# A change to a kernel

A Trainium2 kernel in raw Bass. Each change is traced through the code before it is run; then its result is given, and at the end why.

## The inputs

From the reference program:

~~~python
kernel_name = 'mk_prb_d1_jaxref_r8_d39e0a'
_drawn_inputs = setup_inputs
def setup_inputs(seed: int=0):
    np.random.seed(seed)
    _w = jnp.asarray
    def _L0_attn_setup():
        import jax, jax.numpy as jnp
        import numpy as np
        NUM_BUCKETS = 63
        def _rp_bucket(N):
            rel = jnp.arange(N)[None, :] - jnp.arange(N)[:, None]
            half = NUM_BUCKETS // 2
            return (jnp.clip(rel, -half, half) + half).astype(jnp.int32)
        key = jax.random.key(seed)
        ks = jax.random.split(key, 7)
        B, N, C, H = (4, 128, 128, 16)
        hd = C // H
        g = lambda k, shp, sc: jax.random.normal(k, shp, jnp.float32) * sc
        return {'x': g(ks[0], (B, N, C), 1.0), 'w_qkv': g(ks[1], (3 * C, C), C ** (-0.5)), 'w_proj': g(ks[2], (C, C), C ** (-0.5)), 'b_proj': jnp.zeros((C,), jnp.float32), 'rpe_q_table': g(ks[3], (H, hd, NUM_BUCKETS), 0.02), 'rpe_k_table': g(ks[4], (H, hd, NUM_BUCKETS), 0.02), 'rpe_v_table': g(ks[5], (H, NUM_BUCKETS, hd), 0.02)}
    _L0_attn_in = _L0_attn_setup()
    def _L0_ffn_setup():
        import jax, jax.numpy as jnp
        import numpy as np
        E = 64
        K = 6
        CAP = 64
        ROUTE_SCALE = 1.0
        key = jax.random.key(seed)
        ks = jax.random.split(key, 9)
        B, S, D, I = (2, 128, 128, 88)
        SI = 2 * I
        s = 0.02
        return {'x': jax.random.normal(ks[0], (B, S, D), jnp.float32), 'gate_w': jax.random.normal(ks[1], (E, D), jnp.float32) * s, 'gate_b': jnp.zeros((E,), jnp.float32), 'w1': jax.random.normal(ks[2], (E, I, D), jnp.float32) * s, 'w2': jax.random.normal(ks[3], (E, D, I), jnp.float32) * s, 'w3': jax.random.normal(ks[4], (E, I, D), jnp.float32) * s, 'ws1': jax.random.normal(ks[5], (SI, D), jnp.float32) * s, 'ws2': jax.random.normal(ks[6], (D, SI), jnp.float32) * s, 'ws3': jax.random.normal(ks[7], (SI, D), jnp.float32) * s}
    _L0_ffn_in = _L0_ffn_setup()
    _d = {'L0_attn_x': _L0_attn_in['x'], 'L0_attn_w_qkv': _L0_attn_in['w_qkv'], 'L0_attn_w_proj': _L0_attn_in['w_proj'], 'L0_attn_b_proj': _L0_attn_in['b_proj'], 'L0_attn_rpe_q_table': _L0_attn_in['rpe_q_table'], 'L0_attn_rpe_k_table': _L0_attn_in['rpe_k_table'], 'L0_attn_rpe_v_table': _L0_attn_in['rpe_v_table'], 'L0_ffn_gate_w': _L0_ffn_in['gate_w'], 'L0_ffn_gate_b': _L0_ffn_in['gate_b'], 'L0_ffn_w1': _L0_ffn_in['w1'], 'L0_ffn_w2': _L0_ffn_in['w2'], 'L0_ffn_w3': _L0_ffn_in['w3'], 'L0_ffn_ws1': _L0_ffn_in['ws1'], 'L0_ffn_ws2': _L0_ffn_in['ws2'], 'L0_ffn_ws3': _L0_ffn_in['ws3']}
    _x0 = _d['L0_attn_x']
    _d['L0_attn_x'] = jax.random.normal(jax.random.fold_in(jax.random.key(seed), 1), (4, 1024, 128), dtype=_x0.dtype)
    del _x0
    return _d
def setup_inputs(seed=0):
    import zlib
    import numpy as np
    out = dict(_drawn_inputs(seed))
    spreads = {'L0_attn_b_proj': (0.0, 0.367), 'L0_ffn_gate_b': (0.0, 0.8)}
    factors = {'L0_attn_rpe_q_table': 39.96,
     'L0_attn_rpe_k_table': 64.0,
     'L0_attn_rpe_v_table': 16.493,
     'L0_ffn_gate_w': 8.0,
     'L0_ffn_w1': 8.0,
     'L0_ffn_w2': 8.0,
     'L0_ffn_w3': 8.0,
     'L0_ffn_ws1': 8.0,
     'L0_ffn_ws2': 8.0,
     'L0_ffn_ws3': 8.0}
    for name, (base, spread) in spreads.items():
        noise = np.random.default_rng([zlib.crc32(name.encode()), seed]).standard_normal(out[name].shape)
        drawn = base * np.exp(spread * noise) if base else spread * noise
        out[name] = jnp.asarray(drawn.astype(out[name].dtype))
    for name, factor in factors.items():
        out[name] = (out[name] * factor).astype(out[name].dtype)
    return out
~~~

## The kernel

This version passes the check below. Parts that the changes do not touch are left out, as marked.

~~~python
from contextlib import ExitStack
import concourse.bass as bass
from concourse import mybir
F32 = mybir.dt.float32
BF16 = mybir.dt.bfloat16
I32 = mybir.dt.int32
ALU = mybir.AluOpType
ACT = mybir.ActivationFunctionType
AX = mybir.AxisListType
P = 128
COMBOS = 6
K_PART = [0, 0, 1, 1, 0, 2]
Q_PART = [0, 1, 0, 1, 2, 0]
TILE = 32
WIN = 3 * TILE
SPAN = 6 * TILE
REACH = SPAN + P - 1
VARS = 2
DIST = 4 * TILE - 1
ROW_M = 64
ROW_L = 73
ROW_K = 73
ROWS = 79
FAR = ROWS - ROW_M
LOW = DIST - 1
DROW = 1024 + 128
SLOTS = 16
BLOCK = 1024
PER_HEAD = 1007
EXTRA = 9
START = 58
RAMP = 54
LAG = 6
RING = 5
BIG = 1.0e30
def wait(eng, sem, value):
    if not isinstance(value, int) or value > 0:
        eng.wait_ge(sem, value)
def span(lo, hi, half):
    lo, hi = max(lo, 512 * half), min(hi, 512 * half + 512)
    return (lo, hi) if lo < hi else None
def value_variant(r):
    return 1 if r <= -2 else 0
def value_kind(variant, s):
    if variant == 0:
        return 0
    if variant == 1:
        return 1
    r = {2: -1, 3: 4}.get(variant, variant - 4)
    return None if abs(s - r) <= 1 else (0 if s < r else 1)
def program(nc, x, wqkvg, w_proj, b_proj, rk_far, rq_far, rk_dist, rq_dist, rv_rows, rv_far,
            gate_b, w13, w2, ws1, ws3, ws2, ident_c, tri_c, kconst_c, vmask_c, slot_c, out):
    B, N, C = x.shape
    T = B * N
    NB = T // P
    G = T // 512
    H = 16
    HD = C // H
    HEADS = B * H
    NJ = N // P
    E = gate_b.shape[1]
    I = w13.shape[3]
    QUADS = E // 4
    assert (T // 512) % 2 == 0 and QUADS % 2 == 0
    SC = float(HD) ** -0.5
    CAP = 64
    hm = 30
    LISTS = 25
    ctx = ExitStack()
    with ctx:
        def sb(name, shape, dt=F32):
            return ctx.enter_context(nc.sbuf_tensor(name, shape, dt))
        def sem(name):
            return ctx.enter_context(nc.semaphore(name))
        def dram(name, shape, dt=F32):
            return nc.dram_tensor(name, shape, dt, kind="Internal").ap()
# ... lines 77 to 88 left out
        X = sb("X", [P, NB, C])
        XNA = sb("XNA", [P, NB, C])
        VR = sb("VR", [P, B, NJ, H, HD])
        TV = sb("TV", [P, H, VARS, HD])
        PT = sb("PT", [P, TILE + NJ * N + TILE])
# ... lines 94 to 98 left out
        WT = sb("WT", [P, 3, 2 * N])
# ... lines 100 to 104 left out
        WP = sb("WP", [P, NJ, SPAN])
        TOE = sb("TOE", [P, SPAN, HD])
# ... lines 107 to 113 left out
        ident = sb("ident", [P, P])
# ... lines 115 to 122 left out
        KT = sb("KT", [P, CAP + T // 8])
# ... lines 124 to 129 left out
        LG = LGt[:, :].rearrange("p (a e) -> p a e", e=E)
        def cut(t, at, shape, dt=F32):
            n = 1
            for s in shape[1:]:
                n *= s
            w = n if dt == F32 else n // 2
            a = t[:, at:at + w]
            if dt != F32:
                a = a.bitcast(dt)
            names = " ".join("abcd"[:len(shape) - 1])
            kw = {"abcd"[k]: shape[k + 1] for k in range(len(shape) - 1)}
            return (a.rearrange(f"p ({names}) -> p {names}", **kw) if len(shape) > 2 else a), at + w
        at = 0
        QB = NB // 4
        RB, at = cut(ew2, 0, [P, QB, E])
        RV66, at = cut(ew, 0, [P, QB, E + 2])
        WPf = WP[:, :, :].rearrange("p a b -> p (a b)")
        TOEf = TOE[:, :, :].rearrange("p a b -> p (a b)")
        CF, fz = cut(PT, 0, [P, 512])
        QR, fz = cut(PT, fz, [P, 512])
        KR, CR = WPf[:, 0:512], WPf[:, 512:N]
        QP0, fz = cut(PT, fz, [P, 3, 512], BF16)
        QP = [QP0]
        KP = [cut(TOEf, 0, [P, 3, 512], BF16)[0]]
        CP = [cut(TOEf, 768, [P, 3, 512], BF16)[0]]
# ... lines 155 to 167 left out
        CT = WTf[:, 2 * N:3 * N].rearrange("p (a n) -> p a n", a=2)
        WTb = WTf.bitcast(BF16).rearrange("p (r s j n) -> p r s j n", r=3, s=4, j=NJ)
        at = 0
        HG, at = cut(WTf, at, [P, 2, 512])
        wq_s, at = cut(WTf, at, [P, 3 * C + E])
        ws1_s, at = cut(WTf, at, [P, 2 * I])
        ws3_s, at = cut(WTf, at, [P, 2 * I])
        ws2_s, at = cut(WTf, at, [P, 2, C])
        bp_s, at = cut(WTf, at, [P, C])
        cqk, at = cut(WTf, at, [P, 2, 2 * H])
        st6, at = cut(WTf, at, [P, NB, 6])
        mean, at = cut(WTf, at, [P, NB])
        rstd, at = cut(WTf, at, [P, NB])
        tmpn, at = cut(WTf, at, [P, 2, NB])
        assert at <= 3072
        ygf = yg[:, :]
        at = 0
        gb_s, at = cut(ygf, at, [P, E])
        trib, at = cut(ygf, at, [P, P], BF16)
        rmax, at = cut(ygf, at, [P, NB])
        rsum, at = cut(ygf, at, [P, NB])
        top8, at = cut(ygf, at, [P, NB, 8])
        pcol, at = cut(ygf, at, [P, 1])
# ... lines 191 to 198 left out
        LGf = LGt[:, :]
        W13, W2, XB = [], [], []
        for t13, t2, tx in ((ew, ew2, exb[:, :, :].rearrange("p a c -> p (a c)")),
                            (XNAf[:, 0:2048], XNAf[:, 704:2048], XNAf[:, 1216:2048]),
                            (XNAf[:, 2048:4096], XNAf[:, 2752:4096], XNAf[:, 3264:4096]),
                            (LGf, LGf[:, 704:2048], LGf[:, 1216:2048]),
                            (ygf, WPf[:, 0:4 * C], WPf[:, 4 * C:7 * C])):
            W13.append(t13[:, 0:8 * I].rearrange("p (m w i) -> p m w i", w=2, i=I))
            W2.append(t2[:, 0:4 * C].rearrange("p (m c) -> p m c", c=C))
            XB.append(tx[:, 0:2 * (C + E)].rearrange("p (a c) -> p a c", c=C + E))
        SETS = len(W13)
        assert 8 * I == 704
        XBT = [TOEf[:, 256 * p:256 * p + 256] for p in range(2)]
        EH = [TOEf[0:I, 512 + 256 * p:768 + 256 * p] for p in range(2)]
        EG = [dq_e[0:I, 256 * p:256 * p + 256] for p in range(2)]
        EY = [dq_s[:, 512 * p:512 * p + 256].rearrange("p (a n) -> p a n", n=P) for p in range(2)]
        Y = XNA
        PS = ctx.enter_context(nc.psum_tensor("PS", [P, 8, 512], F32))
        MISC = PS[:, 6:8, :].rearrange("p a b -> p (a b)")
        w_in, x_in, c_in, tabs_in = sem("w_in"), sem("x_in"), sem("c_in"), sem("tabs_in")
        zero_set, zeros_out, acc_zeroed, zcol_set = (
            sem("zero_set"), sem("zeros_out"), sem("acc_zeroed"), sem("zcol_set"))
        psum_zeroed, pads_set = sem("psum_zeroed"), sem("pads_set")
        dve_step, cut_step = sem("dve_step"), sem("cut_step")
        bn_done, max_step, rden_ready = sem("bn_done"), sem("max_step"), sem("rden_ready")
        stats_ready, rstd_ready = sem("stats_ready"), sem("rstd_ready")
# ... lines 225 to 248 left out
        aj_psum, aj_high, aj_copied, aj_mid, aj_parts, aj_out = (
            sem("aj_psum"), sem("aj_high"), sem("aj_copied"), sem("aj_mid"), sem("aj_parts"), sem("aj_out"))
        win_in, toe_in, toe_out = [sem("win_in0"), sem("win_in1")], sem("toe_in"), sem("toe_out")
        y_psum, ym_ready = sem("y_psum"), sem("ym_ready")
        v_ready, pv_done, o_copied, fin_psum, on_ready = (
            sem("v_ready"), sem("pv_done"), sem("o_copied"), sem("fin_psum"), sem("on_ready"))
        ex_T, ex_Tc, ex_h, ex_silu, ex_g, ex_y, ex_yc, ex_out = (
            sem("ex_T"), sem("ex_Tc"), sem("ex_h"),
            sem("ex_silu"), sem("ex_g"), sem("ex_y"), sem("ex_yc"), [sem("ex_out0"), sem("ex_out1")])
        w13_in = [sem(f"w13_in{k}") for k in range(SETS)]
        w2_in = [sem(f"w2_in{k}") for k in range(SETS)]
        xb_in = [sem(f"xb_in{k}") for k in range(SETS)]
        rel_done, paced = sem("rel_done"), sem("paced")
        y_added = sem("y_added")
        pj_T, pj_Tc, pj_y, pj_add, stored = (
            sem("pj_T"), sem("pj_Tc"), sem("pj_y"), sem("pj_add"), sem("stored"))
        def live(h, c):
            return c is None or 0 <= h < HEADS
        def iterations(eng, body):
            for h in range(-4, hm):
                body(0, h, True)
            yield
            for h in range(hm, HEADS + 2):
                body(0, h, True)
        def routing(h):
            q, j = divmod(h + 3, 7)
            return (q, j) if 0 <= q < 4 else (None, None)
        def fresh(h):
            return h % 2 == 0 or h == hm - 1
        def after(g, count, n=1):
            return not isinstance(g, int) or g + n < count
        def projected(h, s):
            n = G // 4
            return {(HEADS, 10): range(0, n), (HEADS + 1, 0): range(n, 2 * n), (HEADS + 1, 8): range(2 * n, 3 * n),
                    (None, None): range(3 * n, G)}.get((h, s), ())
        def load_w13(eng, e):
            k = e % SETS
            eng.dma_start(W13[k].rearrange("p (j a) w i -> p j (a w i)", j=2),
                          w13.rearrange("p (j m) w i -> p j m (w i)", j=2)[:, :, 2 * e:2 * e + 2, :].rearrange("p j a n -> p j (a n)")
                          ).then_inc(w13_in[k], 16)
        def load_w2(eng, e):
            k = e % SETS
            eng.dma_start(W2[k][0:I, :, :].rearrange("p (j a) c -> p j (a c)", j=2),
                          w2.rearrange("i (j m) c -> i j m c", j=2)[:, :, 2 * e:2 * e + 2, :].rearrange("i j a c -> i j (a c)")
                          ).then_inc(w2_in[k], 16)
        def place(h):
            pair, r = divmod(h, 2 * H)
            return 2 * pair + r % 2, r // 2
        def rows(t, offset, pattern):
            return bass.AP(t.tensor, offset, pattern)
        QUERIES = 16 * 4
        KEYS = 16 * 3
        STORES = 16 * (3 + 3 + 4)
        ZEROS = 16 * 3
        ACC_ZEROS = 16 * ((T + P) // (2 * (C + E)))
        ROWS_OUT = 16 * (G + 4)
        block = ctx.enter_context(nc.Block())
        @block.sync
        def _(sp):
            def parts_out(dst, src, part, sem_):
                for n in range(0, COMBOS, 2):
                    a, b = part[n], part[n + 1]
                    s = src[:, a:a + 1, :].ap
                    view = bass.AP(src.tensor, src[:, a:a + 1, :].offset,
                                   [list(s[0]), [(b - a) * src.ap[1][0], 2], list(s[-1])])
                    sp.dma_start(dst[:, n:n + 2, :], view).then_inc(sem_, 16)
# ... lines 315 to 342 left out
            def stores(g, p, k2):
                tok = bass.ds(g * 512, 512)
                sp.wait_ge(q_cut, g + 1)
                parts_out(q_stack[:, :, tok], QP[p], Q_PART, stacks_out[p])
                sp.wait_ge(k_cut, g + 1)
                parts_out(k_stack[:, :, tok], KP[p], K_PART, stacks_out[p])
                sp.wait_ge(c_cut, g + 1)
                for m in range(2):
                    sp.dma_start(q_far[:, 3 * m:3 * m + 3, tok], CP[p][16 * m:16 * m + 16, :, :]).then_inc(stacks_out[p], 16)
                    sp.dma_start(k_far[:, 3 * m:3 * m + 3, tok], CP[p][32 + 16 * m:48 + 16 * m, :, :]).then_inc(stacks_out[p], 16)
# ... lines 353 to 361 left out
            def load_queries(h):
                (b, hh), r = place(h), h % RING
                tok = slice(b * N, b * N + N)
                sp.dma_start(Qs[0:48, r, :], q_stack[hh * HD:hh * HD + HD, :, tok].rearrange("d n t -> (d n) t")).then_inc(stack_in[r], 16)
                sp.dma_start(tab[0:48, r, :, :],
                             tab_stack[hh * HD:hh * HD + HD, :, :, :].rearrange("d n v p -> (d n) v p")).then_inc(stack_in[r], 16)
                sp.dma_start(Qs[ROW_M:ROW_M + 3, r, :], zero_d).then_inc(stack_in[r], 16)
                sp.dma_start(Qs[ROW_M + 6:ROW_M + 12, r, :], q_far[hh, :, tok]).then_inc(stack_in[r], 16)
            def load_keys(h):
                (b, hh), r = place(h), h % RING
                tok = slice(b * N, b * N + N)
                sp.dma_start(Ks[0:48, r, :], k_stack[hh * HD:hh * HD + HD, :, tok].rearrange("d n t -> (d n) t")).then_inc(keys_in[r], 16)
                for m, row in ((0, ROW_M + 3), (1, ROW_M + 12)):
                    sp.dma_start(Ks[row:row + 3, r, :], k_far[hh, 3 * m:3 * m + 3, tok]).then_inc(keys_in[r], 16)
            def load_results(n):
                sp.dma_start(Y[:, 8 * n:8 * n + 8, :], yb_d[n * 1024:(n + 1) * 1024, :].rearrange("(a p) c -> p a c", p=P)).then_inc(y_in[n], 16)
            def shear(p, part):
                return rows(aj_d, (3 * p + part) * P * N + TILE - 1, [[N - 1, TILE], [TILE * N, 4], [1, N]])
# ... lines 380 to 451 left out
            for e in range(QUADS):
                if e + SETS < QUADS:
                    sp.wait_ge(ex_h, e + 1)
                    load_w13(sp, e + SETS)
                    sp.wait_ge(ex_y, e + 1)
                    load_w2(sp, e + SETS)
                sp.wait_ge(ex_yc, e + 1)
                sp.dma_start(yb_d[e * 4 * CAP:(e + 1) * 4 * CAP, :].rearrange("(a p) c -> p a c", p=P), EY[e % 2]
                             ).then_inc(ex_out[e % 2], 16)
            for p in range(2):
                sp.wait_ge(ex_out[p], 16 * (QUADS // 2))
            load_results(0)
            for _ in steps:
                pass
            for r in range(RING):
                sp.wait_ge(stack_in[r], QUERIES * len(range(r, HEADS, RING)))
                sp.wait_ge(keys_in[r], KEYS * len(range(r, HEADS, RING)))
            sp.wait_ge(dq_out, 16 * HEADS)
            ov = out.rearrange("b (j p) c -> p (b j) c", p=P)
            for g in range(G):
# ... lines 472 to 475 left out
        def _(pool):
# ... lines 477 to 488 left out
            def group(g, p, k2):
                def gstep(ins, k):
                    ins.then_inc(cut_step, 1)
                    pool.wait_ge(cut_step, g * 4 + k)
                pool.wait_ge(kf_ready, g + 1)
                gstep(pool.tensor_tensor(KR, KF, KP[p][:, 0, :], ALU.subtract), 1)
                gstep(pool.tensor_tensor(KP[p][:, 1, :], KR, zero_row, ALU.add), 2)
                gstep(pool.tensor_tensor(KR, KR, KP[p][:, 1, :], ALU.subtract), 3)
                pool.tensor_tensor(KP[p][:, 2, :], KR, zero_row, ALU.add).then_inc(k_cut, 1)
                pool.wait_ge(c_half, g + 1)
                gstep(pool.tensor_tensor(CR[0:64, :], CR[0:64, :], CP[p][0:64, 1, :], ALU.subtract), 4)
                pool.tensor_tensor(CP[p][0:64, 2, :], CR[0:64, :], zero_row[0:64, :], ALU.add).then_inc(c_cut, 1)
            for g in range(G):
                group(g, g % 2, g // 2)
            def dispatch(e):
                k = e % SETS
                for a in range(2):
                    n = 2 * e + a
                    pool.indirect_dma_start(
                        out=XB[k][:, a, :], out_offset=None, in_=xn_d,
                        in_offset=bass.IndirectOffsetOnAxis(ap=tok_i[:, 0, n:n + 1], axis=0),
                        bounds_check=T - 1, oob_is_err=False,
                    ).then_inc(xb_in[k], 16)
            def combine(n, half):
                pool.wait_ge(y_in[n // 8], 16)
                wait(pool, acc_added, 16 * (2 * n + half))
                pool.indirect_dma_start(
                    out=acc_d, out_offset=bass.IndirectOffsetOnAxis(ap=tok_i[:, 1 + half, n:n + 1], axis=0),
                    in_=Y[:, n, :], in_offset=None, bounds_check=T + P - 1, oob_is_err=True, compute_op=ALU.add,
                ).then_inc(acc_added, 16)
            def window(h, part):
                pool.wait_ge(s2_read, SLOTS * h + 8 * part + 8)
                if part == 0:
                    wait(pool, y_psum, h)
                base = PT[:, 4 * part * (N + P):4 * part * (N + P) + SPAN]
                src = rows(base, base.offset, [list(base.ap[0]), [N + P, 4], [1, SPAN]])
                pool.tensor_copy(WP[:, 4 * part:4 * part + 4, :], src).then_inc(win_in[part], 1)
# ... lines 526 to 564 left out
            for e in range(QUADS - SETS):
                pool.wait_ge(ex_yc, e + 1)
                dispatch(e + SETS)
            pool.wait_ge(ex_yc, QUADS)
            for _ in steps:
                pass
        @block.tensor
        def _(pe):
            def mm(o, l, r, start=True, stop=True):
                return pe.matmul(o, l, r, start=start, stop=stop, skip_group_check=True)
            def pause(count):
                for _ in range(count):
                    pe.sem_inc(paced, 1)
# ... lines 578 to 580 left out
            def transposes(g):
                pe.wait_ge(xn_ready, g + 1)
                wait(pe, z_added, g - 1)
                for q in range(4):
                    ins = pe.transpose(PS[:, 0, q * P:(q + 1) * P], XNA[:, 4 * g + q, :], ident[:, :])
                ins.then_inc(xt_psum, 1)
            def shared_out(g):
                pe.wait_ge(sh_ready, 2 * g + 2)
                for q in range(4):
                    for a in range(2):
                        ins = mm(PS[:, 0, q * P:(q + 1) * P], HG[0:I, a, q * P:(q + 1) * P], ws2_s[0:I, a, :],
                                 start=q == 0 and a == 0, stop=a == 1)
                ins.then_inc(z_psum, 1)
            def group(g, p, k2):
                XTp = XT[:, p, :]
                pe.wait_ge(xt_ready, g + 1)
                wait(pe, cf_ready, g)
                mm(PS[:, 1, :], wq_s[:, 0:C], XTp).then_inc(qk_psum, 1)
                wait(pe, vg_copied, g)
                for q in range(4):
# ... lines 601 to 603 left out
                if not isinstance(g, int) or g > 0:
                    shared_out(g - 1)
                mm(PS[:, 2, :], wq_s[:, C:2 * C], XTp).then_inc(qk_psum, 1)
                mm(PS[0:I, 5, :], ws1_s[:, 0:I], XTp)
                mm(PS[0:I, 6, :], ws3_s[:, 0:I], XTp).then_inc(sh_psum, 1)
                mm(PS[0:I, 7, :], ws1_s[:, I:2 * I], XTp)
                pe.wait_ge(kf_ready, g + 1)
                mm(PS[0:I, 2, :], ws3_s[:, I:2 * I], XTp).then_inc(sh_psum, 1)
                if after(g, G):
                    transposes(g + 1)
                pe.wait_ge(qf_ready, g + 1)
                mm(PS[0:32, 1, :], cqk[:, 0, :], QF)
                mm(PS[32:64, 1, :], cqk[:, 1, :], KF).then_inc(c_psum, 1)
            transposes(0)
            pe.wait_ge(w_in, 16 * 13)
# ... lines 619 to 628 left out
            def keys_by_expert(q):
                pe.wait_ge(key_ready, q + 1)
                for a in range(4):
                    ins = pe.transpose(PS[:, 7, a * P:(a + 1) * P], RB[:, 2 * a:2 * a + 2, :].rearrange("p a e -> p (a e)"), ident[:, :])
                ins.then_inc(key_psum, 1)
            def lists_by_slot():
                pe.wait_ge(lists_ready, 1)
                for k in range(2):
                    ins = mm(PS[CAP * k:CAP * k + CAP, 7, 0:tiles], slots[tiles * k:tiles * k + tiles, :],
                             ident[tiles * k:tiles * k + tiles, tiles * k:tiles * k + tiles])
                ins.then_inc(lists_psum, 1)
            def bias(bank, half, J, r):
                ins = None
                for s in range(4):
                    t = 4 * J + s
                    w = span(TILE * (t - 1), TILE * (t + 2), half)
                    w = w and (max(w[0], 0), min(w[1], N))
                    if w and w[0] < w[1]:
                        a = w[0] - TILE * (t - 1)
                        ins = mm(PS[TILE * s:TILE * s + TILE, bank, w[0] - 512 * half:w[1] - 512 * half],
                                 eye3[0:WIN, :], WTb[0:WIN, r, s, J, a:a + w[1] - w[0]], start=False)
                return ins
            def scores(bank, half, J, r, r3):
                pieces = []
                for s in range(4):
# ... lines 654 to 671 left out
            def unit(i, c, u, which):
                h, r = c, c % RING
                ready, read, bank = ((s1_ready, s1_read, 0), (s2_ready, s2_read, 2))[which]
                if which == 0 and u == 0:
                    pe.wait_ge(stack_in[r], QUERIES * (h // RING + 1))
                    pe.wait_ge(keys_in[r], KEYS * (h // RING + 1))
                    pe.wait_ge(wt_in[h % 3], 48 * (h // 3 + 1))
                if which == 1 and u == 0:
                    pe.wait_ge(mrow_in, 48 * (h + 1))
                wait(pe, read, SLOTS * h + u - 1)
                J, half = u // 2, u % 2
                scores(bank + u % 2, half, J, r, h % 3).then_inc(ready, 1)
            def values(i, c, J):
                h, p = 4 * i + c, c % 2
# ... lines 686 to 699 left out
                PTJ = PT[:, TILE + N * J:TILE + N * J + N].rearrange("p (t q x) -> p t q x", q=4, x=TILE)
# ... lines 701 to 708 left out
            def near(h):
                for b, k in [(8 + 8 * q + a, 0) for a in range(8) for q in range(4)] + [(b, -1) for b in range(8)] + [(b, 1) for b in range(40, 48)]:
                    to = (b - 8) % 32
                    q, a = to // 8, to % 8
                    J0, J1 = max(0, -k), min(NJ, NJ - k)
                    ins = mm(PS[TILE * q:TILE * q + TILE, 6, 32 * a + 4 * (J0 + k):32 * a + 4 * (J1 + k)],
                             TOE[:, SPAN - 4 * b - 4:SPAN - 4 * b, :].rearrange("p a b -> p (a b)"), WP[:, J0:J1, 4 * b:4 * b + 4],
                             start=k == 0 and a == 0)
                ins.then_inc(y_psum, 1)
            def misc_free(h, *which):
                for s, v, *per in which:
                    most = HEADS
                    wait(pe, s, (per[0] if per else 1) * (v if not isinstance(v, int) else min(v, most)))
            def project(groups, heads):
                def columns_of(g):
                    wait(pe, pj_Tc, g - 1)
                    for q in range(4):
                        ins = pe.transpose(PS[:, g % 2, q * P:(q + 1) * P], VR[:, g // 2, 2 * q + g % 2, :, :].rearrange("p h d -> p (h d)"), ident[:, :])
                    ins.then_inc(pj_T, 1)
                pe.wait_ge(on_ready, heads)
                pe.wait_ge(s2_read, SLOTS * HEADS)
                columns_of(groups[0])
                for g in groups:
                    if g + 1 in groups:
                        columns_of(g + 1)
                    pe.wait_ge(pj_Tc, g + 1)
                    wait(pe, pj_add, g - 1)
                    for q in range(4):
                        ins = mm(PS[:, 2 + g % 2, q * P:(q + 1) * P], CT[:, g % 2, q * P:(q + 1) * P], wp[:, :], start=q == 0)
                    ins.then_inc(pj_y, 1)
            def iteration(i, c, peeled):
                h = 4 * i + c
                on = lambda n: (not peeled) or 0 <= c + n < HEADS
                q_r, j_r = routing(h)
                for s in range(SLOTS):
                    if s == 0 and j_r == 3:
                        pe.wait_ge(key_read, q_r + 1)
                    if s == 2 and h == LISTS + 1:
                        misc_free(h, (dq_copied, h + 4))
                        lists_by_slot()
                    if s == 4 and h == LISTS + 1:
                        pe.wait_ge(tok_read, 1)
                    if projected(h if peeled else -1, s):
                        project(projected(h, s), HEADS - 1 if s == 8 else HEADS // 2)
                    if on(1):
                        unit(i, c + 1, s, 0)
                    if s == 1 and on(0):
                        pe.wait_ge(top_ready, h + 1)
                        misc_free(h, (dq_copied, h + 4))
                        pe.transpose(PS[0:TILE, 6, 0:P], top[:, :], ident[:, :]).then_inc(top_psum, 1)
                    if s == 11 and on(4):
                        r = (h + 4) % RING
                        pe.wait_ge(stack_in[r], QUERIES * ((h + 4) // RING + 1))
                        misc_free(h, (top_read, h + 1), (on_ready, h - 1), (aj_copied, h + 4, 2))
                        for a in range(2):
                            ins = mm(MISC[:, 512 * a:512 * a + 512], tab[:, r, 0, :], Qs[:, r, 512 * a:512 * a + 512])
                        ins.then_inc(dq_psum, 1)
                    if s >= LAG and on(0):
# ... lines 767 to 775 left out
                    if s == 5 and on(3):
# ... lines 777 to 780 left out
                        for part in range(2):
                            bank = 6 + part
                            for a in range(4):
                                J = 4 * part + a
# ... lines 785 to 787 left out
                            for a in range(4):
                                J = 4 * part + a
# ... lines 790 to 820 left out
            def columns_of_four(e):
                p, k = e % 2, e % SETS
                pe.wait_ge(xb_in[k], 32 * (e // SETS + 1))
                wait(pe, ex_Tc, e - 1)
                for a in range(2):
                    ins = pe.transpose(PS[:, p, a * P:(a + 1) * P], XB[k][:, a, 0:C], ident[:, :])
                ins.then_inc(ex_T, 1)
            def hidden(e):
                p, k = e % 2, e % SETS
                pe.wait_ge(w13_in[k], 16 * (e // SETS + 1))
                pe.wait_ge(ex_Tc, e + 1)
                wait(pe, ex_g, e - 1)
                for m in range(4):
                    for w in range(2):
                        half, a = m // 2, m % 2
                        at = a * P + half * CAP
                        ins = mm(PS[0:I, 2 + p, (4 * w + m) * CAP:(4 * w + m + 1) * CAP], W13[k][:, m, w, :],
                                 XBT[p][:, at:at + CAP], start=m == 0 and w == 0)
                ins.then_inc(ex_h, 1)
            columns_of_four(0)
            hidden(0)
            columns_of_four(1)
            for e in range(QUADS):
                p, k = e % 2, e % SETS
                if e + 1 < QUADS:
                    hidden(e + 1)
                if e + 2 < QUADS:
                    columns_of_four(e + 2)
                pause(9)
                pe.wait_ge(ex_g, e + 1)
                pe.wait_ge(w2_in[k], 16 * (e // SETS + 1))
                wait(pe, ex_yc, e - 1)
                for m in range(4):
                    half, a = m // 2, m % 2
                    ins = mm(PS[CAP * half:CAP * half + CAP, 6 + p, a * C:(a + 1) * C], EG[p][:, m * CAP:(m + 1) * CAP],
                             W2[k][0:I, m, :], start=a == 0)
                ins.then_inc(ex_y, 1)
            pe.wait_ge(ex_yc, QUADS)
            for _ in steps:
                pass
            project(projected(None, None), HEADS)
        @block.scalar
        def _(act):
            act.wait_ge(stats_ready, 1)
            act.activation(rstd, rstd, ACT.Sqrt).then_inc(rstd_ready, 1)
            def columns(g, p):
                act.wait_ge(xt_psum, g + 1)
                wait(act, sh_psum, 2 * g - 2)
                act.activation(XT[:, p, :], PS[:, 0, :], ACT.Copy).then_inc(xt_ready, 1)
            def group(g, p, k2):
                act.wait_ge(qk_psum, 2 * g + 1)
# ... lines 872 to 874 left out
                act.activation(QF, PS[:, 1, :], ACT.Copy, scale=SC)
                act.activation(QP[p][:, 0, :], PS[:, 1, :], ACT.Copy, scale=SC).then_inc(qf_ready, 1)
                act.wait_ge(qk_psum, 2 * g + 2)
                wait(act, k_cut, g)
                act.activation(KF, PS[:, 2, :], ACT.Copy)
                act.activation(KP[p][:, 0, :], PS[:, 2, :], ACT.Copy).then_inc(kf_ready, 1)
                wait(act, sh_ready, 2 * g)
                for a in range(2):
                    act.wait_ge(sh_psum, 2 * g + a + 1)
                    act.activation(EX[0:I, a, :], PS[0:I, 5 + 2 * a, :], ACT.Silu).then_inc(sh_silu, 1)
                if after(g, G):
                    columns(g + 1, 1 - p)
                act.wait_ge(c_psum, g + 1)
                wait(act, c_cut, g)
                act.activation(CF[0:64, :], PS[0:64, 1, :], ACT.Copy)
                act.activation(CP[p][0:64, 0, :], PS[0:64, 1, :], ACT.Copy).then_inc(cf_ready, 1)
            columns(0, 0)
            act.wait_ge(tv_ready, 1)
# ... lines 893 to 897 left out
            def route_exps(q):
                act.wait_ge(route_max, q + 1)
                act.activation(RB[:, :, :].rearrange("p a e -> p (a e)"), RB[:, :, :].rearrange("p a e -> p (a e)"),
                               ACT.Exp).then_inc(route_exp, 1)
            def keys_out(q):
                act.wait_ge(key_psum, q + 1)
                wait(act, list_of, q)
                act.activation(KT[:, CAP:CAP + 512], PS[:, 7, :], ACT.Copy).then_inc(key_read, 1)
            def halves_together():
                act.wait_ge(halves_ready, 1)
                for k in range(2):
                    act.activation(KT[0:E, CAP * k:CAP * k + CAP], lists[E * k:E * k + E, :], ACT.Copy).then_inc(halves_in, 1)
            def exps(i, c, u):
                h = 4 * i + c
                act.wait_ge(s2_ready, SLOTS * h + u + 1)
                J, half = u // 2, u % 2
                if isinstance(h, int) and h == 0 and u == 0:
                    act.wait_ge(pt_free, 1)
                if half == 0:
                    wait(act, pv_done, NJ * (h - 1) + J + 1)
                    wait(act, win_in[J // 4], h)
                act.activation(PT[:, TILE + N * J + 512 * half:TILE + N * J + 512 * half + 512],
                               PS[:, 2 + u % 2, :], ACT.Exp).then_inc(s2_read, 1)
            def project(groups):
                for g in groups:
                    act.wait_ge(pj_T, g + 1)
                    wait(act, pj_y, g - 1)
                    act.activation(CT[:, g % 2, :].rearrange("p (t q x) -> p q t x", q=4, x=TILE),
                                   PS[:, g % 2, :].rearrange("p (q t x) -> p q t x", q=4, x=TILE), ACT.Copy).then_inc(pj_Tc, 1)
            def iteration(i, c, peeled):
                h = 4 * i + c
                on = lambda n: (not peeled) or 0 <= c + n < HEADS
                for s in range(SLOTS):
                    if projected(h if peeled else -1, s):
                        project(projected(h, s))
                    if s == 11 and on(4):
                        act.wait_ge(dq_psum, h + 5)
                        wait(act, dq_out, 16 * (h + 4))
                        act.activation(dq_e[:, :], MISC, ACT.Copy).then_inc(dq_copied, 1)
                    if s in (5, 6) and on(3):
                        part = s - 5
                        act.wait_ge(aj_psum, 2 * h + 7 + part)
                        wait(act, aj_out, 16 * (h + 3))
                        act.activation(ajp[:, 0, 4 * part:4 * part + 4, 0:DIST],
                                       PS[:, 6 + part, :].rearrange("p (a n) -> p a n", n=P)[:, :, 0:DIST],
                                       ACT.Copy).then_inc(aj_high, 1)
                    if s == 12 and routing(h)[1] == 0:
                        route_exps(routing(h)[0])
# ... lines 946 to 953 left out
                    if s == 4 and on(-2):
                        act.wait_ge(rel_done, h - 1)
                        act.wait_ge(fin_psum, h - 1)
                        act.activation(Oev[:, c % 2, :], PS[:, 4 + c % 2, 0:256], ACT.Copy).then_inc(o_copied, 1)
            steps = iterations(act, iteration)
            next(steps)
            act.wait_ge(y_psum, hm - 1)
            act.wait_ge(dq_out, 16 * (hm + 4))
            def copy_columns(e, p):
                act.wait_ge(ex_T, e + 1)
                wait(act, ex_h, e - 1)
                act.activation(XBT[p], PS[:, p, 0:256], ACT.Copy).then_inc(ex_Tc, 1)
            def silu(e, p):
                act.wait_ge(ex_h, e + 1)
                wait(act, ex_g, e - 1)
                act.activation(EH[p], PS[0:I, 2 + p, 0:256], ACT.Silu).then_inc(ex_silu, 1)
            act.wait_ge(aj_out, 16 * (hm + 3))
            copy_columns(0, 0)
            silu(0, 0)
            copy_columns(1, 1)
            for e in range(QUADS):
                if e + 1 < QUADS:
                    silu(e + 1, (e + 1) % 2)
                if e + 2 < QUADS:
                    copy_columns(e + 2, e % 2)
            for _ in steps:
                pass
            project(projected(None, None))
        @block.vector
        def _(dve):
            n = [0]
            def step(ins):
                n[0] += 1
                ins.then_inc(dve_step, 1)
                dve.wait_ge(dve_step, n[0])
# ... lines 989 to 1006 left out
            def rows_of(g):
                for q in range(4):
                    ins = dve.tensor_scalar(XNA[:, 4 * g + q, :], X[:, bass.ds(g * 4 + q, 1), :].rearrange("p a c -> p (a c)"),
                                            mean[:, bass.ds(g * 4 + q, 1)], rstd[:, bass.ds(g * 4 + q, 1)],
                                            ALU.subtract, ALU.mult)
                ins.then_inc(xn_ready, 1)
            def shared_add(g):
                dve.wait_ge(z_psum, g + 1)
                dve.tensor_tensor(X[:, bass.ds(g * 4, 4), :], X[:, bass.ds(g * 4, 4), :],
                                  PS[:, 0, :].rearrange("p (q c) -> p q c", q=4), ALU.add).then_inc(z_added, 1)
            PER = 4
            def far_half(g, p, gstep):
                dve.wait_ge(cf_ready, g + 1)
                gstep(dve.tensor_tensor(CR[0:64, :], CF[0:64, :], CP[p][0:64, 0, :], ALU.subtract))
                dve.tensor_copy(CP[p][0:64, 1, :], CR[0:64, :]).then_inc(c_half, 1)
            def group(g, p, k2):
                k = [0]
                def gstep(ins):
                    k[0] += 1
                    ins.then_inc(dve_step, 1)
                    dve.wait_ge(dve_step, g * PER + (base + k[0]))
# ... lines 1028 to 1046 left out
                for a in range(2):
                    dve.wait_ge(sh_silu, 2 * g + a + 1)
                    dve.tensor_tensor(HG[0:I, a, :], PS[0:I, 6 if a == 0 else 2, :], EX[0:I, a, :], ALU.mult).then_inc(sh_ready, 1)
                far_half(g, p, gstep)
                assert k[0] == PER
# ... lines 1052 to 1062 left out
            step(dve.tensor_tensor(cqk[:, :, H:2 * H], cqk[:, :, H:2 * H], cqk[:, :, 0:H], ALU.subtract))
            dve.tensor_scalar(cqk[:, 1, :], cqk[:, 1, :], SC, None, ALU.mult).then_inc(cqk_scaled, 1)
            dve.wait_ge(tv_psum, 1)
            step(dve.tensor_copy(TV[:, :, :, :].rearrange("p h v d -> p v h d"),
# ... lines 1067 to 1092 left out
            def over_e(a):
                return a.unsqueeze(2).broadcast_to([P, QB, E])
            def route(q, j, s):
# ... lines 1096 to 1105 left out
                if (j, s) == (1, 5):
                    dve.tensor_tensor(LG[:, b8, :], RB, over_e(rsum[:, b8]), ALU.mult).then_inc(scores_ready, 1)
                if (j, s) == (1, 10):
                    dve.wait_ge(scores_ready, q + 1)
# ... lines 1110 to 1119 left out
                if (j, s) == (2, 10):
                    dve.scalar_tensor_tensor(out=RB, in0=RV66[:, :, 0:E], scalar=-BIG, in1=over_e(tcol[:, b8]),
                                             op0=ALU.is_equal, op1=ALU.mult).then_inc(key_ready, 1)
                if s in (5, 10, 12, 15) and 3 <= j:
                    r, replace = divmod(4 * (j - 3) + (5, 10, 12, 15).index(s), 2)
# ... lines 1125 to 1131 left out
                    elif q < 3:
                        dve.tensor_copy(KT[:, 0:CAP], lists[:, :]).then_inc(list_of, 1)
                    else:
                        dve.sem_inc(halves_ready, 1)
            def merge(r):
                if r == 0:
                    dve.wait_ge(halves_in, 2)
                both = KT[0:E, 0:2 * CAP]
                first = slots[:, 8 * r:8 * r + 8]
                step(dve.max(first, both))
                if r < 7:
                    step(dve.match_replace(both, first, both, -1.0))
                else:
                    dve.sem_inc(lists_ready, 1)
# ... lines 1146 to 1167 left out
            dve.memset(ajp[:, :, :, DIST:P], 0.0)
            def project(groups):
                dve.wait_ge(y_added, G)
                for g in groups:
                    dve.wait_ge(pj_y, g + 1)
                    dve.tensor_tensor(X[:, g * 4:g * 4 + 4, :], X[:, g * 4:g * 4 + 4, :],
                                      PS[:, 2 + g % 2, :].rearrange("p (a c) -> p a c", a=4), ALU.add).then_inc(pj_add, 1)
            dve.sem_inc(psum_zeroed, 1)
            def iteration(i, c, peeled):
                h = 4 * i + c
                on = lambda m: (not peeled) or 0 <= c + m < HEADS
                for s in range(SLOTS):
# ... lines 1180 to 1191 left out
                        def hstep(ins, m):
                            ins.then_inc(max_step, 1)
                            dve.wait_ge(max_step, 4 * h + m)
# ... lines 1195 to 1211 left out
                    if s == 9 and on(-2):
# ... lines 1213 to 1219 left out
                        dve.tensor_tensor(dst, o[:, :, :, 0:HD], rden[:, :, :].unsqueeze(3).broadcast_to([P, 4, 2, HD]),
                                          ALU.mult).then_inc(on_ready, 1)
                    if s in (6, 7) and on(3):
                        part = s - 6
                        if h == hm:
                            dve.wait_ge(ex_out[part], 16 * (QUADS // 2))
                        dve.wait_ge(aj_high, 2 * h + 7 + part)
                        src = PS[:, 6 + part, :].rearrange("p (a n) -> p a n", n=P)[:, :, 0:DIST]
# ... lines 1228 to 1230 left out
                    if s == 13 and on(-1):
                        dve.wait_ge(y_psum, h)
                        wait(dve, rel_done, h - 1)
                        dve.tensor_tensor(Ym[:, :].rearrange("p (t a x) -> p a t x", t=NJ, x=4),
                                          PS[:, 6, 0:256].rearrange("p (a t x) -> p a t x", t=NJ, x=4),
                                          ymask[:, :].unsqueeze(1).unsqueeze(1).broadcast_to([P, 8, NJ, 4]),
                                          ALU.mult).then_inc(ym_ready, 1)
                    q_r, j_r = routing(h)
                    if q_r is not None:
# ... lines 1240 to 1244 left out
                if c == -1:
                    dve.wait_ge(zeros_out, ZEROS)
                    dve.wait_ge(toe_out, 48)
                    for p in range(2):
                        dve.wait_ge(stacks_out[p], STORES * (G // 2))
                    dve.memset(PT[:, 0:TILE], 0.0)
                    dve.memset(PT[:, TILE + NJ * N:], 0.0).then_inc(pt_free, 1)
            steps = iterations(dve, iteration)
            next(steps)
            dve.wait_ge(dq_out, 16 * (hm + 4))
            def silu(e, p, k):
                dve.wait_ge(ex_silu, e + 1)
                wait(dve, ex_y, e - 1)
                dve.tensor_tensor(EG[p], PS[0:I, 2 + p, 256:512], EH[p], ALU.mult).then_inc(ex_g, 1)
            def weighted(e):
                p, k = e % 2, e % SETS
                dve.wait_ge(ex_y, e + 1)
                wait(dve, ex_out[p], 16 * (e // 2))
                for a in range(2):
                    for half in range(2):
                        at = slice(CAP * half, CAP * half + CAP)
                        n = C + 2 * e + a + tiles * half
                        ins = dve.tensor_scalar(EY[p][at, a, :], PS[at, 6 + p, a * C:(a + 1) * C], XB[k][at, a, n:n + 1], None, ALU.mult)
                ins.then_inc(ex_yc, 1)
            dve.wait_ge(aj_out, 16 * (hm + 3))
            silu(0, 0, 0)
# ... lines 1271 to 1277 left out
def kernel(**inputs):
# ... lines 1279 to 1282 left out
    H, HD, NBK = a["attn_rpe_q_table"].shape
    C = H * HD
    E, D = a["ffn_gate_w"].shape
    I = a["ffn_w1"].shape[1]
    f32 = np.float32
    def by_distance(table, sign):
        return table[..., np.clip(sign * (np.arange(P) - (DIST // 2)), -31, 31) + 31]
    def rows_by_distance(table, sign):
        return by_distance(table, sign).reshape(C, P)
    def far(table, lower, upper):
        t = np.zeros((H, HD, 2, H), f32)
        for h in range(H):
            t[h, :, 0, h] = table[h, :, lower]
            t[h, :, 1, h] = table[h, :, upper]
        return t.reshape(C, 2 * H)
# ... lines 1298 to 1334 left out
    for name, v in arrays.items():
        v = np.ascontiguousarray(v)
        feed[f"in_{name}"] = v
        args.append(nc.dram_tensor(f"in_{name}", v.shape, mybir.dt.from_np(v.dtype), kind="ExternalInput").ap())
    out = nc.dram_tensor("out_0", a["attn_x"].shape, F32, kind="ExternalOutput").ap()
# ... lines 1340 to 1343 left out
~~~

## The check

Each version is built for the chip and then run in the instruction-level simulator with its race detector on. The run must end, and the outputs must be finite and agree with the reference within bounds. A version can fail by a data race, a semaphore race, a deadlock, NaN or inf, wrong values, a read of memory that it has not written, or a refusal by the build. The simulator fills memory that was never written with NaN and refuses most reads of bytes that still belong to an earlier tile.

## Change 1, to the kernel above

~~~diff
--- before.py
+++ after.py
@@ -30,6 +30,7 @@
 EXTRA = 9
 START = 58
 RAMP = 54
+QUAD = 4
 LAG = 6
 RING = 5
 BIG = 1.0e30
@@ -209,7 +210,8 @@
         SETS = len(W13)
         assert 8 * I == 704
         XBT = [TOEf[:, 256 * p:256 * p + 256] for p in range(2)]
-        EH = [TOEf[0:I, 512 + 256 * p:768 + 256 * p] for p in range(2)]
+        EH = [TOEf[:, 512 + 2 * I * p:512 + 2 * I * (p + 1)].rearrange("p (a i) -> p a i", i=I) for p in range(2)]
+        GT = [TOEf[:, 512 + 2 * I * (2 + p):512 + 2 * I * (3 + p)].rearrange("p (a i) -> p a i", i=I) for p in range(2)]
         EG = [dq_e[0:I, 256 * p:256 * p + 256] for p in range(2)]
         EY = [dq_s[:, 512 * p:512 * p + 256].rearrange("p (a n) -> p a n", n=P) for p in range(2)]
         Y = XNA
@@ -258,6 +260,7 @@
         w13_in = [sem(f"w13_in{k}") for k in range(SETS)]
         w2_in = [sem(f"w2_in{k}") for k in range(SETS)]
         xb_in = [sem(f"xb_in{k}") for k in range(SETS)]
+        ex_gT, ex_gc = sem("ex_gT"), sem("ex_gc")
         rel_done, paced = sem("rel_done"), sem("paced")
         y_added = sem("y_added")
         pj_T, pj_Tc, pj_y, pj_add, stored = (
@@ -278,9 +281,9 @@
         def after(g, count, n=1):
             return not isinstance(g, int) or g + n < count
         def projected(h, s):
-            n = G // 4
-            return {(HEADS, 10): range(0, n), (HEADS + 1, 0): range(n, 2 * n), (HEADS + 1, 8): range(2 * n, 3 * n),
-                    (None, None): range(3 * n, G)}.get((h, s), ())
+            early = G // 2
+            return {(HEADS, 10): range(0, early // 2), (HEADS + 1, 0): range(early // 2, early),
+                    (None, None): range(early, G)}.get((h, s), ())
         def load_w13(eng, e):
             k = e % SETS
             eng.dma_start(W13[k].rearrange("p (j a) w i -> p j (a w i)", j=2),
@@ -749,7 +752,7 @@
                     if s == 4 and h == LISTS + 1:
                         pe.wait_ge(tok_read, 1)
                     if projected(h if peeled else -1, s):
-                        project(projected(h, s), HEADS - 1 if s == 8 else HEADS // 2)
+                        project(projected(h, s), HEADS // 2)
                     if on(1):
                         unit(i, c + 1, s, 0)
                     if s == 1 and on(0):
@@ -831,28 +834,37 @@
                 pe.wait_ge(ex_Tc, e + 1)
                 wait(pe, ex_g, e - 1)
                 for m in range(4):
-                    for w in range(2):
-                        half, a = m // 2, m % 2
-                        at = a * P + half * CAP
-                        ins = mm(PS[0:I, 2 + p, (4 * w + m) * CAP:(4 * w + m + 1) * CAP], W13[k][:, m, w, :],
-                                 XBT[p][:, at:at + CAP], start=m == 0 and w == 0)
+                    half, a = m // 2, m % 2
+                    at = a * P + half * CAP
+                    ins = mm(PS[CAP * half:CAP * half + CAP, 2 + p, 2 * I * a:2 * I * (a + 1)], XBT[p][:, at:at + CAP],
+                             W13[k][:, m, :, :].rearrange("p w i -> p (w i)"), start=a == 0)
                 ins.then_inc(ex_h, 1)
+            def turned(e):
+                p = e % 2
+                pe.wait_ge(ex_g, e + 1)
+                pe.wait_ge(ex_Tc, min(e + 2, QUADS))
+                wait(pe, ex_gc, e - 1)
+                for a in range(2):
+                    ins = pe.transpose(PS[0:I, 1 - p, 256 + a * P:256 + (a + 1) * P], GT[p][:, a, :], ident[:, :])
+                ins.then_inc(ex_gT, 1)
             columns_of_four(0)
             hidden(0)
             columns_of_four(1)
             for e in range(QUADS):
                 p, k = e % 2, e % SETS
+                turned(e)
                 if e + 1 < QUADS:
                     hidden(e + 1)
                 if e + 2 < QUADS:
                     columns_of_four(e + 2)
-                pause(9)
-                pe.wait_ge(ex_g, e + 1)
+                pause(QUAD)
+                pe.wait_ge(ex_gc, e + 1)
                 pe.wait_ge(w2_in[k], 16 * (e // SETS + 1))
                 wait(pe, ex_yc, e - 1)
                 for m in range(4):
                     half, a = m // 2, m % 2
-                    ins = mm(PS[CAP * half:CAP * half + CAP, 6 + p, a * C:(a + 1) * C], EG[p][:, m * CAP:(m + 1) * CAP],
+                    at = a * P + half * CAP
+                    ins = mm(PS[CAP * half:CAP * half + CAP, 6 + p, a * C:(a + 1) * C], EG[p][:, at:at + CAP],
                              W2[k][0:I, m, :], start=a == 0)
                 ins.then_inc(ex_y, 1)
             pe.wait_ge(ex_yc, QUADS)
@@ -966,12 +978,17 @@
             def silu(e, p):
                 act.wait_ge(ex_h, e + 1)
                 wait(act, ex_g, e - 1)
-                act.activation(EH[p], PS[0:I, 2 + p, 0:256], ACT.Silu).then_inc(ex_silu, 1)
+                act.activation(EH[p], PS[:, 2 + p, 0:4 * I].rearrange("p (a x) -> p a x", a=2)[:, :, 0:I], ACT.Silu).then_inc(ex_silu, 1)
+            def copy_turned(e, p):
+                act.wait_ge(ex_gT, e + 1)
+                wait(act, ex_y, e - 1)
+                act.activation(EG[p], PS[0:I, 1 - p, 256:512], ACT.Copy).then_inc(ex_gc, 1)
             act.wait_ge(aj_out, 16 * (hm + 3))
             copy_columns(0, 0)
             silu(0, 0)
             copy_columns(1, 1)
             for e in range(QUADS):
+                copy_turned(e, e % 2)
                 if e + 1 < QUADS:
                     silu(e + 1, (e + 1) % 2)
                 if e + 2 < QUADS:
@@ -1254,8 +1271,9 @@
             dve.wait_ge(dq_out, 16 * (hm + 4))
             def silu(e, p, k):
                 dve.wait_ge(ex_silu, e + 1)
-                wait(dve, ex_y, e - 1)
-                dve.tensor_tensor(EG[p], PS[0:I, 2 + p, 256:512], EH[p], ALU.mult).then_inc(ex_g, 1)
+                wait(dve, ex_gT, e - 1)
+                dve.tensor_tensor(GT[p], PS[:, 2 + p, 0:4 * I].rearrange("p (a x) -> p a x", a=2)[:, :, I:2 * I], EH[p],
+                                  ALU.mult).then_inc(ex_g, 1)
             def weighted(e):
                 p, k = e % 2, e % SETS
                 dve.wait_ge(ex_y, e + 1)
~~~

### Trace

1. Hunks in order.
 - A constant `QUAD = 4`.
 - `EH` becomes two [128, 2, 88] views of `TOEf`. New `GT` views follow them in `TOEf`.
 - New semaphores `ex_gT`, `ex_gc`.
 - `projected`: groups 4 and 5 leave slot (HEADS+1, 8) for the tail.
 - PE `iteration`: the head count passed is always `HEADS // 2`.
 - `hidden`: operands swapped; output in banks 2+p has tokens on partitions.
 - New `turned`: transposes `GT` into bank 1-p, columns 256:512.
 - PE loop: `turned(e)` first, `pause(QUAD)`, wait on `ex_gc`, `EG` indexed by `at`.
 - ACT: `silu` over 128 partitions; new `copy_turned` writes `EG`.
 - DVE: `silu` writes `GT` and waits on `ex_gT`.

2. Space. `TOE` has SPAN*HD = 192*8 = 1536 words. `XBT` takes 0:512, `EH` 512:688 and 688:864, `GT` 864:1040 and 1040:1216. These are disjoint and inside the tile. The old `EH` ended at 1024, so 1024:1216 is newly used. `KP` and `CP` also alias `TOEf`, but belong to the setup groups. The printed expert-phase aliases use no other part of `TOEf`; lines 191 to 198 are left out.

3. Is `TOE` free when DVE, a new writer there in the expert phase, stores `GT`? DVE `silu(0)` waits `ex_silu` 1. ACT raises it after `act.wait_ge(y_psum, hm - 1)`, which covers the `near` reads, so the order reaches DVE. After the phase, the SP expert loop waits `ex_yc` up to 16. That follows `ex_y`, hence `ex_gc`, hence `ex_gT`, hence the last `GT` read. `ex_yc` closes the far end for later SP loads.

4. Shapes of `hidden`. The stationary operand is `XBT[p][:, at:at + CAP]`, [128, 64]; the moving one is `W13[k][:, m, :, :]` as [128, 176]. The output is [64, 176] at partitions 64*half, columns 176*a. The row ends at 352 of 512, inside one bank. m=0 (half 0, a 0) starts; m=1 does not; m=2 (half 1, a 0) starts; m=3 does not. Does the second start clear the first half? The PSUM page of the Trainium skill says a start clears written bits only over the bank on the quadrants written: partitions 0-63 for m=0 and 64-127 for m=2. m=1 then finds its columns 176:352 clear and overwrites, and m=3 likewise. All 128 rows and 352 columns are written.

5. Layout through the gate. Each 176 columns are (w, i). `[:, :, 0:I]` is w=0 for Silu and `[:, :, I:2 * I]` is w=1. The old code also took Silu of w=0 (columns 0:256) and multiplied by w=1. `GT[p][64*half + slot, a, i]` is transposed to row i, column 256 + 128*a + 64*half + slot. `copy_turned` moves 256:512 into `EG` 0:256. The last matmul reads `at = a * P + half * CAP` with `W2[k][0:I, m, :]`, m = 2*half + a. For m=2 (half 1, a 0), `at` is 64, the rows that expert 2 wrote. The values agree.

6. Transpose operands. In [128, 88] with a 128x128 identity gives [88, 128] at `PS[0:I, ...]`. DVE takes one PSUM input and one SBUF input. ACT reads PSUM and writes SBUF in fp32. All are legal.

7. Could a stale slot bring NaN into the new transpose? `dispatch` skips out-of-bounds rows, so `XB` may keep old data there. `columns_of_four` already transposes `XB` and ACT copies the result, so NaN or inf there would already be read before the gate product. What is left is a stale value finite in `XB` yet overflowing in the gate product, which the old last matmul would have read in `EG` too. Sets 1 and 2 lie in `XNA` (normalised rows), set 3 in `LG`, whose printed writer stores `RB` times `rsum`, set 4 in `WP`, copied from exps in `PT`. The first two are small by those lines. The size of the exps rests on `scores`, partly left out. No line points to an overflow.

8. Banks 0 and 1, first trip. PE issues columns(0) in bank 0, hidden(0) in bank 2, columns(1) in bank 1, then `turned(0)` into bank 1. Does it collide with ACT `copy_columns(1)` reading bank 1? `pe.wait_ge(ex_Tc, min(e + 2, QUADS))` asks for 2, which is that copy done. Then hidden(1) writes bank 3 and columns(2) bank 0, while `copy_turned(0)` reads bank 1.

9. Middle trip, e=7, p=1. `turned(7)` writes bank 0; `copy_columns(8)` has left it by `ex_Tc` 9. `copy_turned(5)` read bank 0 and is covered by `wait(pe, ex_gc, e - 1)` = 6. Then columns(9) writes bank 1, where `copy_turned(6)` read. Its own wait is only `ex_Tc` 8. Is that read ordered? Trip 6 passed `pe.wait_ge(ex_gc, e + 1)` = 7, so the copy is complete. Last trip, e=15: `turned` waits `ex_Tc` 16 and writes bank 0; `ex_gc` 16 is waited before the last `ex_y`. Later users of banks 0 and 1 on PE come after `ex_yc` 16.

10. Buffer reuse.
 - `GT[p]`: DVE `silu(e)` waits `ex_gT` e-1, so turned(e-2) has read it.
 - `EH[p]`: ACT `silu(e)` waits `ex_g` e-1.
 - `EG[p]`: `copy_turned(e)` waits `ex_y` e-1, so matmul e-2 has read it.
 - Bank 2+p: `hidden(e)` waits `ex_g` e-1, and that product follows `ex_silu`, so both readers have left.
 - `EG` lies in `dq_e`: ACT now writes it and keeps its own `act.wait_ge(dq_out, 16 * (hm + 4))`. The next `dq_e` write waits `dq_psum`, which PE raises after the phase.

11. Deadlock on trip e. PE `turned(e)` needs `ex_g` e+1 and `ex_Tc` e+2. ACT trip e-1 supplies silu(e) and copy_columns(e+1) from PE trip e-1's hidden(e) and columns(e+1), both issued before that trip's `ex_gc` wait. ACT `copy_turned(e)` needs `ex_gT` e+1 from the top of PE trip e and `ex_y` e-1 from trip e-2. It precedes ACT `silu(e+1)`, whose `hidden(e+1)` follows `turned(e)` on PE. DVE `silu(e+1)` needs `ex_silu` e+2 and `ex_gT` e, neither of which needs `ex_y` e+1. The DVE loop is left out; with `silu(e+1)` before or after `weighted(e)` no cycle forms. Each new semaphore has one incrementing engine.

12. `projected`, G = 8, early = 4: groups 0-1, 2-3, then 4-7. `VR[:, g // 2]` for groups 0-3 uses batches 0 and 1; `place` puts these in heads 0-31, so `on_ready` 32 suffices. Groups 4-7 wait `on_ready` 64 in `project(projected(None, None), HEADS)`. Groups stay ascending, so `pj_T`, `pj_Tc`, `pj_y` counts hold. ACT calls the same function; the DVE call is left out, but its body takes groups from its argument.

13. `pause(QUAD)` only changes how often `paced` rises, and no printed line waits on it. The two semaphores add little.

14. Forecast. No step ended in a fault. The riskiest new access is `turned` sharing banks 0 and 1 with ACT's copies, closed by the waits on `ex_Tc` e+2 and `ex_gc`. What remains open is the left-out DVE loop and aliases. A pass is expected.

Verdict before the run: it passes the check (chance of passing: 84 in 100).

### Result

The version passed the check.

## Why change 1 passed

A near version failed with a data race:

~~~text
PsumBankConflict: PSUM bank conflict (core 0): Activation READ(PS) and the earlier PE WRITE(PS) both use PSUM bank 0, partitions 0-31, and nothing orders them: the earlier instruction is PE instruction #11856 and engine Activation is only synchronized with PE instructions through #11850.
Prior Instruction I-18190 :  PE Matmult out=[dt.float32@PS_set+128:[[4096, 128], [1, 128]]] in=[dt.float32@ident_set:[[128, 128], [1, 128]], dt.float32@XNA_set+3456:[[4096, 128], [1, 128]]] start_tensor_calc=True stop_tensor_calc=True is_transpose=True tile_size=(128, 128) tile_position=(0, 0)  update:S[ex_T]++1
[cut]
~~~

From that version to this one:

~~~diff
--- before.py
+++ after.py
@@ -843,7 +843,8 @@
                 p = e % 2
                 pe.wait_ge(ex_g, e + 1)
+                pe.wait_ge(ex_Tc, min(e + 2, QUADS))
                 wait(pe, ex_gc, e - 1)
                 for a in range(2):
-                    ins = pe.transpose(PS[0:I, p, 256 + a * P:256 + (a + 1) * P], GT[p][:, a, :], ident[:, :])
+                    ins = pe.transpose(PS[0:I, 1 - p, 256 + a * P:256 + (a + 1) * P], GT[p][:, a, :], ident[:, :])
                 ins.then_inc(ex_gT, 1)
             columns_of_four(0)
@@ -982,5 +983,5 @@
                 act.wait_ge(ex_gT, e + 1)
                 wait(act, ex_y, e - 1)
-                act.activation(EG[p], PS[0:I, p, 256:512], ACT.Copy).then_inc(ex_gc, 1)
+                act.activation(EG[p], PS[0:I, 1 - p, 256:512], ACT.Copy).then_inc(ex_gc, 1)
             act.wait_ge(aj_out, 16 * (hm + 3))
             copy_columns(0, 0)
~~~

The transposed gate product shares PSUM banks 0 and 1 with the transposed tokens, so that is where the change could break. On trip e, `columns_of_four(e + 2)` writes bank p with no wait on `copy_turned(e)`. The change puts `turned(e)` in bank `1 - p`, so the two touch different banks. `pe.wait_ge(ex_Tc, min(e + 2, QUADS))` keeps `turned(e)` off bank 1-p until ACT has copied the tokens of e+1. `pe.wait_ge(ex_gc, e + 1)` then finishes the copy before the next trip writes that bank.

The near version put both in bank p. Its message names a PE transpose from `XNA_set+3456` that raises `ex_T`. Offset 3456 is 3264 + 192, the second half of set 2's `XB`, so in bank 0 the first fit is `columns_of_four(2)`. The Activation read is likely `copy_turned(0)`: after #11850, four `hidden(1)` matmuls and two transposes reach #11856. Columns 0:256 and 256:512 differ, but the deciding rule is by bank. The message says so, and the Trainium skill's PSUM page agrees for one bank and quadrant.

On a chip. No chip run of this version is shown, and a pass in the simulator leaves that open.

The trace in hindsight. The forecast was right. Steps 8 and 9 decided it: they ran `turned`, `copy_turned` and `columns_of_four` through the first, a middle and the last trip and closed each meeting in banks 0 and 1 with the `ex_Tc` and `ex_gc` waits. Step 7 stayed partly a guess: `scores` is partly left out, and set 0's `exb` was not listed. Steps 2, 11 and 12 rested on left-out lines too, namely the remaining aliases and the DVE loop and call. The pass settles those doubts for the simulator's inputs; stale slots with other inputs are not run.

To carry over. When a new PE result is placed in a PSUM bank that another pipeline stage already uses, list every PE write to that bank until the reader's semaphore is waited on, and compare by bank and quadrant, since disjoint columns do not separate them.
